# A change to a kernel

A Trainium2 kernel in raw Bass. Each change is traced through the code before it is run; then its result is given, and at the end why.

## The inputs

From the reference program:

~~~python
kernel_name = 'mk_decoder_preln_d1_seqx_r4_e64f81'
~~~

The reference program's inputs, by name, type and shape:

~~~text
x: float32 [8, 256, 512]
ctx_2048: float32 [8, 256, 512]
L0_attn_Wq: float32 [512, 512]
L0_attn_Wk: float32 [512, 128]
L0_attn_Wv: float32 [512, 128]
L0_attn_Wo: float32 [512, 512]
L0_xattn_ssm_kernel: float32 [32, 512]
L0_xattn_D: float32 [32]
L0_ffn_w_gate: float32 [2048, 512]
L0_ffn_w_up: float32 [2048, 512]
L0_ffn_w_down: float32 [512, 2048]
L0_ffn_subln_weight: float32 [2048]
~~~

## The kernel

This version passes the check below. Parts that the changes do not touch are left out, as marked.

~~~python
from contextlib import ExitStack
import concourse.bass as bass
from concourse import mybir
ALU = mybir.AluOpType
ACT = mybir.ActivationFunctionType
# ... lines 6 to 11 stand in the diff
TT = T // P
CK = C // P
HKV, G, DH = 4, 4, 32
HQ = HKV * G
NV = TT * HKV
H2, HD = 32, 8
L = C
LB = L // P
PAIRS = HD * (HD + 1) // 2
KROW = 640
FF = 2048
NT = B * TT
WCH = 12
LN_EPS, RMS_EPS, SUB_EPS, Q_EPS = 1e-5, 1.1920929e-07, 1e-6, 1e-5
RSQRT_GUESS = float(0x5F3759DF)
MAGIC = 12582912.0
def pair_at(i):
    return i * HD - i * (i - 1) // 2
class Signal:
    def __init__(self, sem, per):
        self.sem, self.per = sem, per
    def at(self, turn, n):
        return turn * self.per + n
def wait(eng, signal, turn, n):
    eng.wait_ge(signal.sem, signal.at(turn, n))
def apart(eng):
    eng.nop(nofuse=True)
def spread(ap, n):
    return ap[:, :, None].broadcast_to([ap.shape[0], ap.shape[1], n])
def attention(nc, ctx, m, x, ctxt, wq, wv, wo, ssm, dskip, wall, krows):
    def sb(name, shape, dt=F32):
# ... lines 43 to 48 stand in the diff
    ve1, rs1, ve4, rs4 = (sb(n, [P, TT]) for n in ("ve1", "rs1", "ve4", "rs4"))
# ... lines 50 to 77 stand in the diff
    s_bn2, s_mv2, s_ve4, s_rs4, s_xn2 = sig("s_bn2", 2), sig("s_mv2", 2), sig("s_ve4"), sig("s_rs4"), sig("s_xn2", 2)
    s_q2t, s_q2e = sig("s_q2t", 2), sig("s_q2e", 2)
# ... lines 80 to 88 stand in the diff
        sp.dma_start(wq_s[:], wq.rearrange("(k p) n -> p k n", p=P)).then_inc(d_wq.sem, 16)
        sp.dma_start(m.x[:, TT:, :], xv[:, TT:, :]).then_inc(d_x.sem, 16)
# ... lines 91 to 106 stand in the diff
        wait(sp, s_pv, B - 1, 2)
        big = m.big.rearrange("p (n d) -> p n d", d=T)
        for lo, hi, s in ((0, T // 2, m.d_c0), (T // 2, T, m.d_c)):
# ... lines 110 to 172 stand in the diff
            for bank, values, sig_ in ((SB, False, s_den), (OB, True, s_pv)):
                for gp in range(2):
                    for s in range(TT):
                        for kv in range(HKV):
                            mm = pe.matmul(bank[kv * DH:(kv + 1) * DH, gp, :],
                                           vo[:, s, kv * DH:(kv + 1) * DH] if values else m.ones[:, 0:DH],
                                           pt[:, s, kv, gp * C:(gp + 1) * C],
                                           start=(s == 0), stop=(s == TT - 1))
                    mm.then_inc(sig_.sem, 1)
        def project(i, first):
            if first:
                pe.wait_ge(d_wo.sem, 16)
            for t in range(TT):
                wait(pe, s_y, i, 2)
                for k in range(CK):
# ... lines 188 to 257 stand in the diff
                if t == 0 and has_prev:
                    wait(act, s_sso, i - 1, 2)
                elif t == 1:
                    wait(act, s_sso, i, 1)
                act.activation(osq[:], OB[:, t, :], ACT.Square, accum_out=sso[:, t:t + 1]
                               ).then_inc(s_sso.sem, 1)
        def weight_sums(i):
            for r in range(2):
# ... lines 266 to 288 stand in the diff
            return m.x[:, bass.ds(i * TT + t, 1), :].rearrange("p o c -> p (o c)")
        def layer_norm_stats(i, stats, mv, ve, bn, agg, var):
            apart(dve)
            for t in range(TT):
                nc.vector.bn_stats(stats[:, t, :], row(i, t)).then_inc(bn.sem, 1)
            for t in range(TT):
                wait(dve, bn, i, t + 1)
                apart(dve)
# ... lines 297 to 354 stand in the diff
            wait(dve, s_ro, i, 1)
            for t in range(TT):
                nc.vector.scalar_tensor_tensor(row(i, t), OB[:, t, :], ro[:, t:t + 1], row(i, t),
                                               ALU.mult, ALU.add).then_inc(s_x1.sem, 1)
            wait(dve, s_x1, i, 2)
            layer_norm_stats(i, stats2, mv2, ve4, s_bn2, s_mv2, s_ve4)
            wait(dve, s_rs4, i, 1)
            for t in range(TT):
                nc.vector.tensor_scalar(xn2[:, t, :], row(i, t), mv2[:, t, 0:1], rs4[:, t:t + 1],
                                        ALU.subtract, ALU.mult).then_inc(s_xn2.sem, 1)
        def weight_sums():
            dve.wait_ge(s_abs.sem, WCH)
            nc.vector.tensor_reduce(wsum[:], m.wabs.rearrange("p (w k) -> p w k", w=3), AX.X, ALU.add
                                    ).then_inc(c_sum.sem, 1)
        def weight_means():
            dve.wait_ge(c_tot.sem, 1)
            nc.vector.tensor_scalar(m.wmean[:], MB[:, 0, 0:3], 1.0 / (FF * C), Q_EPS, ALU.mult, ALU.max
                                    ).then_inc(c_mean.sem, 1)
            dve.wait_ge(c_mean.sem, 1)
# ... lines 374 to 422 stand in the diff
        pool.wait_ge(c_ident.sem, 1)
# ... lines 424 to 438 stand in the diff
    eng.dma_start(m.toep[r][:], bass.AP(krows.tensor, h * KROW, [[1, P], [1, L]])).then_inc(m.d_toep[r].sem, 16)
def context_products(nc, m, h, r):
    n_lb = LB * B
    c = m.big.rearrange("p (n d) -> p n d", n=n_lb)
    kv = m.kv[r].rearrange("p l (b s) -> p (l b) s", s=PAIRS)
    for i in range(HD):
        n = HD - i
        last = nc.gpsimd.tensor_tensor(kv[:, :, pair_at(i):pair_at(i) + n], c[:, :, bass.ds(h * HD + i, n)],
                                       c[:, :, bass.ds(h * HD + i, 1)].broadcast_to([P, n_lb, n]), ALU.mult)
    return last
def convolutions(pe, m, r):
    for lb in range(LB):
        for d in range(lb + 1):
            mm = pe.matmul(m.ps[:, LB * r + lb, 0:B * PAIRS], m.toep[r][:, d * P:(d + 1) * P],
                           m.kv[r][:, lb - d, :], start=(d == 0), stop=(d == lb))
    return mm
def convolve(nc, ctx, m, wall, krows):
    def sb(name, shape, dt=F32):
        return ctx.enter_context(nc.sbuf_tensor(name, shape, dt))
    def sig(name, per=1):
        return Signal(ctx.enter_context(nc.semaphore(name)), per)
    NB = LB * B
    qo = m.qo.rearrange("p l b n -> p (l b) n")
    ys = [sb(f"ys{r}", [P, LB, B * PAIRS]) for r in range(2)]
    z = [sb(f"z{r}", [P, NB, HD, HD]) for r in range(2)]
    d_wc = [sig("d_wc0"), sig("d_wc1")]
    s_ys, s_z, s_z0, s_red = (sig(n) for n in ("s_ys", "s_z", "s_z0", "s_red"))
    s_rnd, s_tern = sig("s_rnd"), sig("s_tern")
    PR = H2 // 2
    block = ctx.enter_context(nc.Block())
    def multiply_feature(eng, h, r, i):
        y = ys[r].rearrange("p l (b s) -> p (l b) s", s=PAIRS)
        n, at = HD - i, pair_at(i)
        last = eng.tensor_tensor(z[r][:, :, i:HD, i], y[:, :, at:at + n],
                                 qo[:, :, bass.ds(h * HD + i, 1)].broadcast_to([P, NB, n]), ALU.mult)
        if i < HD - 1:
            last = eng.tensor_tensor(z[r][:, :, i, i + 1:HD], y[:, :, at + 1:at + n],
                                     qo[:, :, bass.ds(h * HD + i + 1, n - 1)], ALU.mult)
        return last
    @block.sync
    def _(sp):
        def load_weights(n, r):
            sp.dma_start(m.wst[:, r, :], wall[bass.ds(n, 1)].rearrange("o p n -> (o p) n")
                         ).then_inc(d_wc[r].sem, 16)
        for r in range(2):
            load_weights(r, r)
        with sp.Fori(1, PR) as i:
            for r in range(2):
                sp.wait_ge(m.s_conv.sem, 2 * i + r - 1)
                load_toeplitz(sp, m, krows, 2 * i + r, r)
    @block.gpsimd
    def _(pool):
        def multiply(h, r, first=False):
            pool.wait_ge(s_ys.sem, h + 1)
            if not first:
                pool.wait_ge(s_red.sem, h - 1)
            multiply_feature(nc.gpsimd, h, r, 0).then_inc(s_z0.sem, 1)
        def turn(i, r, first=False):
            h = 2 * i + r
            pool.wait_ge(m.s_conv.sem, h - 1)
            context_products(nc, m, h, r).then_inc(m.s_kv.sem, 1)
            multiply(h - 2, r, first)
        for r in range(2):
            turn(1, r, first=True)
        with pool.Fori(2, PR) as i:
            for r in range(2):
                turn(i, r)
# ... lines 506 to 508 left out
    def _(pe):
# ... lines 510 to 514 left out
        with pe.Fori(1, PR) as i:
# ... lines 516 to 519 left out
    def _(act):
        def empty(r, conv_count):
            act.wait_ge(m.s_conv.sem, conv_count)
            act.copy(ys[r][:], m.ps[:, 4 * r:4 * r + 4, 0:B * PAIRS]).then_inc(s_ys.sem, 1)
# ... lines 524 to 526 left out
        def round_chunk(n, r):
            act.activation(m.wst[:, r, :], m.wst[:, r, :], ACT.Identity, bias=m.magic[:, 0:1],
                           scale=m.wscale[:, bass.ds(n, 1)]).then_inc(s_rnd.sem, 1)
        def sign_chunk(n, r):
            act.activation(m.wt[:, bass.ds(n, 1), :].rearrange("p o n -> p (o n)"), m.wst[:, r, :], ACT.Sign,
# ... lines 532 to 538 left out
        with act.Fori(1, 6) as i:
            for r in range(2):
                act.wait_ge(s_tern.sem, 2 * i + r - 1)
                act.dma_start(m.wst[:, r, :], wall[bass.ds(2 * i + r, 1)].rearrange("o p n -> (o p) n")
# ... lines 543 to 555 left out
    def _(dve):
        def multiply(h, r, count):
            dve.wait_ge(s_ys.sem, count)
            for i in range(1, HD):
                last = multiply_feature(nc.vector, h, r, i)
            last.then_inc(s_z.sem, 1)
        def add_up(h, r, count):
# ... lines 563 to 565 left out
            nc.vector.tensor_reduce(qo[:, :, bass.ds(h * HD, HD)], z[r][:], AX.X, ALU.add).then_inc(s_red.sem, 1)
# ... lines 567 to 575 left out
def ffn(nc, ctx, m, g, out):
    def sb(name, shape, dt=F32):
        return ctx.enter_context(nc.sbuf_tensor(name, shape, dt))
    def two(name, shape, dt=F32):
        return [sb(f"{name}{r}", shape, dt) for r in range(2)]
    def sig(name, per=1):
        return Signal(ctx.enter_context(nc.semaphore("f_" + name)), per)
    IC = FF // C
    FK = FF // P
    gate_w, up_w = m.wt[:, 0:4, :], m.wt[:, 4:8, :]
    down_w = m.wt[:, 8:12, :].rearrange("p a (b n) -> p (a b) n", n=C)
    qo = m.qo.rearrange("p l b n -> p l (b n)")
    gb = sb("gb", [P, FF])
    identb = sb("identb", [P, P], BF16)
    half, w3 = sb("fhalf", [P, 1]), sb("w3", [P, 1])
    conv_part = sb("conv_part", [P, LB, P])
    st, mv, ve, rs = sb("st", [P, 6]), sb("mv3", [P, 2]), sb("ve", [P, 1]), sb("rs", [P, 1])
    xn, xq32, xq = sb("xn3", [P, C]), sb("xq32", [P, C]), two("xq", [P, C], BF16)
# ... lines 594 to 602 left out
    cc, sm, var, r4, cr, mb, bm, rb, qs = (sb(n, [P, 1]) for n in (
# ... lines 604 to 606 left out
    GB, UB, TB, NB, DB = m.ps[:, 0:2, :], m.ps[:, 2:4, :], m.ps[:, 4, :], m.ps[:, 5:7, :], m.ps[:, 7, :]
    tbb = TB.bitcast(BF16)
    nbb = NB.rearrange("p a b -> p (a b)").bitcast(BF16)
    d_g, c_ident, c_half, c_w3 = (sig(n) for n in ("g_in", "ident", "half", "w3"))
    s_turned, s_x2, s_bn, s_mv, s_ve, s_rs, s_xn = (sig(n) for n in (
# ... lines 612 to 624 left out
        turn(0, 0, after=False, last=False)
        turn(1, 1, last=False)
        turn(2, 0, stored=False)
        turn(3, 1, stored=False)
# ... lines 629 to 634 left out
    def _(sp):
        def place(t):
            sp.dma_start(conv_part[:], qo[:, :, bass.ds(t * P, P)]).then_inc(d_place.sem, 16)
        def place_next(t):
            wait(sp, s_turned, t - 1, 1)
            place(t)
        def store(t, r):
            wait(sp, s_fin, t, 1)
            sp.dma_start(outv[bass.ds(t, 1)].rearrange("o p c -> (o p) c"), ot[r][:]).then_inc(d_o[r].sem, 16)
        place(2)
        sp.dma_start(gb[:], g.rearrange("(o n) -> o n", o=1).broadcast_to([P, FF])).then_inc(d_g.sem, 16)
# ... lines 646 to 654 left out
        for r in range(2):
            sp.wait_ge(d_o[r].sem, 16 * NT // 2)
    @block.tensor
    def _(pe):
        def turn_conv_part(t, part=conv_part):
# ... lines 660 to 662 left out
            for k in range(LB):
                mm = pe.transpose(TB[:, k * P:(k + 1) * P], part[:, k, :], m.ident[:])
            mm.then_inc(s_turned.sem, 1)
        def turn_rows(t, r, behind=True):
# ... lines 667 to 669 left out
            for k in range(CK):
                mm = pe.transpose(tbb[:, k * P:(k + 1) * P], xq[r][:, k * P:(k + 1) * P], identb[:])
            mm.then_inc(s_xqt.sem, 1)
        def turn_act(t, r, first=False):
# ... lines 674 to 676 left out
            for k in range(FK):
                mm = pe.transpose(nbb[:, k * P:(k + 1) * P], act8[r][:, k * P:(k + 1) * P], identb[:])
            mm.then_inc(s_a8t.sem, 1)
        def down(t, first=False):
            if not first:
                wait(pe, s_fin, t - 1, 1)
            for k in range(FK):
                if k % (FK // 2) == 0:
                    wait(pe, s_a8e, t, k // (FK // 2) + 1)
                mm = pe.matmul(DB, act8t[:, k, :], down_w[:, k, :], start=(k == 0), stop=(k == FK - 1))
            mm.then_inc(s_dn.sem, 1)
        def turn(t, r, after=True, last=True, rows=True, more=True, stored=True, pair=None):
            wait(pe, s_xqe, t, 1)
            for n in range(IC):
                if n >= 2:
                    wait(pe, s_a, t, n - 1)
                elif after:
                    wait(pe, s_a, t - 1, n + 3)
                for bank, wt, s in ((GB, gate_w, s_g), (UB, up_w, s_u)):
                    for k in range(CK):
                        mm = pe.matmul(bank[:, n % 2, :], xqt[r][:, k, :], wt[:, k, n * C:(n + 1) * C],
                                       start=(k == 0), stop=(k == CK - 1))
                    mm.then_inc(s.sem, 1)
                if n == 0 and rows:
                    turn_conv_part(t + 2)
                if n == 1 and last:
                    turn_act(t - 2, r, first=not stored and r == 0)
                if n == 2 and more:
                    turn_rows(t + 1, 1 - r, behind=rows)
            if last:
                down(t - 2, first=not stored and r == 0)
        pe.wait_ge(c_ident.sem, 2)
# ... lines 709 to 717 left out
    def _(act):
        def relu(t, n):
# ... lines 720 to 722 left out
            act.activation(r2[n % 2][:], rl[n % 2][:], ACT.Square).then_inc(s_r2.sem, 1)
        def square(t, n, after=True):
# ... lines 725 to 730 left out
            act.activation(asq[:], a[n % 2][:], ACT.Square, accum_out=ss[:, n:n + 1]).then_inc(s_as.sem, 1)
        def rows_out(t, r):
            wait(act, s_xqt, t, 1)
            act.copy(xqt[r].rearrange("p k t -> p (k t)"), tbb[:, 0:C]).then_inc(s_xqe.sem, 1)
        def quantise(t, r):
            wait(act, s_qs, t, 1)
            act.activation(act32, act_w[r], ACT.Identity, bias=m.magic[:, 0:1], scale=qs[:]).then_inc(s_a32.sem, 1)
        def turn(t, r, after=True, last=True, rows=True, more=True, stored=True, pair=None):
            relu(t, 0)
            relu(t, 1)
            square(t, 0, after)
            relu(t, 2)
            square(t, 1)
            if more:
                rows_out(t + 1, 1 - r)
            relu(t, 3)
            square(t, 2)
            if after:
                quantise(t - 1, 1 - r)
            square(t, 3)
# ... lines 751 to 754 left out
    def _(dve):
        def row(t):
            return m.x[:, bass.ds(t, 1), :].rearrange("p o c -> p (o c)")
        def rows_x2(t):
            wait(dve, s_turned, t, 1)
            nc.vector.tensor_tensor(row(t), TB, row(t), ALU.add).then_inc(s_x2.sem, 1)
        def rows_stats(t):
            wait(dve, s_x2, t, 1)
            apart(dve)
            nc.vector.bn_stats(st[:], row(t)).then_inc(s_bn.sem, 1)
# ... lines 765 to 768 left out
        def rows_var(t):
            wait(dve, s_mv, t, 1)
            nc.vector.tensor_scalar(ve[:], mv[:, 1:2], LN_EPS, None, ALU.add).then_inc(s_ve.sem, 1)
        def rows_norm(t):
            wait(dve, s_rs, t, 1)
            nc.vector.tensor_scalar(xn[:], row(t), mv[:, 0:1], rs[:], ALU.subtract, ALU.mult).then_inc(s_xn.sem, 1)
        def rows_greatest(t):
            wait(dve, s_xn, t, 1)
            nc.vector.tensor_reduce(mx[:], xn[:], AX.X, ALU.max, apply_absolute_value=True).then_inc(s_mx.sem, 1)
        def rows_scale(t):
# ... lines 779 to 781 left out
            nc.vector.reciprocal(rc[:], cl[:]).then_inc(s_rc.sem, 1)
            nc.vector.tensor_scalar(cx[:], cl[:], 1.0 / 127.0, None, ALU.mult).then_inc(s_cx.sem, 1)
            wait(dve, s_rc, t, 1)
            nc.vector.tensor_scalar(s127[:], rc[:], 127.0, None, ALU.mult).then_inc(s_s127.sem, 1)
            wait(dve, s_cx, t, 1)
            nc.vector.tensor_scalar(cx2[:], cx[:], cx[:], w3[:], ALU.mult, ALU.mult).then_inc(s_cx2.sem, 1)
        def rows_int(t, r):
            wait(dve, s_s127, t, 1)
            nc.vector.tensor_scalar(xq32[:], xn[:], s127[:], MAGIC, ALU.mult, ALU.add).then_inc(s_x32.sem, 1)
            wait(dve, s_cx2, t, 1)
            nc.vector.tensor_scalar(cf_all[:, bass.ds(t, 1)], cx2[:], cx[:], None, ALU.mult).then_inc(s_cf.sem, 1)
            wait(dve, s_x32, t, 1)
            nc.vector.tensor_scalar(xq[r][:], xq32[:], -MAGIC, None, ALU.add).then_inc(s_xq.sem, 1)
        def chunk(t, n, after=True):
# ... lines 796 to 806 left out
        def scale(t, r):
# ... lines 808 to 839 left out
        def turn(t, r, after=True, last=True, rows=True, more=True, stored=True, pair=None):
            chunk(t, 0, after)
            if rows:
                rows_x2(t + 2)
            if after:
                greatest(t - 1, 3, 1 - r)
            if rows:
                rows_stats(t + 2)
            chunk(t, 1, after)
            if after:
                scale(t - 1, 1 - r)
            if rows:
                rows_mean(t + 2)
            if after:
                scale_b(t - 1, 1 - r)
            if rows:
                rows_var(t + 2)
            greatest(t, 0, r)
            if last:
                act_out(t - 2, 0)
            chunk(t, 2)
            if last:
                act_out(t - 2, 1)
            greatest(t, 1, r)
            if rows:
                rows_norm(t + 2)
            chunk(t, 3)
            if rows:
                rows_greatest(t + 2)
                rows_scale(t + 2)
            greatest(t, 2, r)
            if rows:
                rows_int(t + 2, r)
            if last:
                final(t - 2, r, pair - 1 if stored else None)
# ... lines 875 to 898 left out
    def _(pool):
        def power(out, var, ready, done, t):
            wait(pool, ready, t, 1)
            nc.gpsimd.tensor_tensor(out[:], var[:], half[:], ALU.pow).then_inc(done.sem, 1)
# ... lines 903 to 910 left out
        def turn(t, r, after=True, last=True, rows=True, more=True, stored=True, pair=None):
            weigh(t, 0, r)
            if after:
                power(r4, var, s_var, s_r4, t - 1)
            weigh(t, 1, r)
            if rows:
                power(rs, ve, s_ve, s_rs, t + 2)
            weigh(t, 2, r)
            weigh(t, 3, r)
            if after:
                integers(t - 1, 1 - r)
# ... lines 922 to 934 left out
def decoder_layer(nc, x, ctxt, wq, wv, wo, ssm, dskip, wall, g, out):
    krows = nc.dram_tensor("krows", (H2, KROW), F32, kind="Internal").ap()
    with ExitStack() as ctx:
        def sb(name, shape, dt=F32):
            return ctx.enter_context(nc.sbuf_tensor(name, shape, dt))
        m = Memory()
        m.x = sb("x_all", [P, NT, C])
        m.qo = sb("qo", [P, LB, B, T])
        m.big = sb("big", [P, 8192])[:]
        m.ident, m.ones = sb("ident", [P, P]), sb("ones", [P, P])
        m.magic = sb("magic", [P, 2])
        m.wabs, m.wscale, m.wmean = sb("wabs", [P, WCH]), sb("wscale", [P, WCH]), sb("wmean", [P, 3])
        m.ps = ctx.enter_context(nc.psum_tensor("ps", [P, 8, 512], F32))
        m.toep = [sb(f"toep{r}", [P, L]) for r in range(2)]
        m.kv = [sb(f"kv{r}", [P, LB, B * PAIRS]) for r in range(2)]
# ... lines 950 to 983 left out
~~~

## The check

Each version is built for the chip and then run in the instruction-level simulator with its race detector on. The run must end, and the outputs must be finite and agree with the reference within bounds. A version can fail by a data race, a semaphore race, a deadlock, NaN or inf, wrong values, a read of memory that it has not written, or a refusal by the build. The simulator fills memory that was never written with NaN and refuses most reads of bytes that still belong to an earlier tile.

## Change 1, to the kernel above

~~~diff
--- before.py
+++ after.py
@@ -6,6 +6,7 @@
 AX = mybir.AxisListType
 BF16 = mybir.dt.bfloat16
 F32 = mybir.dt.float32
+F32R = mybir.dt.float32r
 I32 = mybir.dt.int32
 P = 128
 B, T, C = 8, 256, 512
@@ -43,6 +44,7 @@
         return ctx.enter_context(nc.sbuf_tensor(name, shape, dt))
     def sig(name, per=1):
         return Signal(ctx.enter_context(nc.semaphore(name)), per)
+    NH = NV + TT * HQ
     wq_s, wv_s, wo_s = sb("wq_s", [P, CK, C]), sb("wv_s", [P, CK, P]), sb("wo_s", [P, CK, C])
     stats, mv = sb("stats", [P, TT, 6]), sb("mv", [P, TT, 2])
     stats2, mv2 = sb("stats2", [P, TT, 6]), sb("mv2", [P, TT, 2])
@@ -50,28 +52,32 @@
     sso, ve3, ro = (sb(n, [P, TT]) for n in ("sso", "ve3", "ro"))
     xn, xt = sb("xn", [P, TT, C]), sb("xt", [P, CK, T])
     xn2 = sb("xn2", [P, TT, C])
-    sq = sb("sq", [P, TT * (HQ + HKV) * DH])
-    ssq, ve2, rqk = (sb(n, [P, TT * (HQ + HKV)]) for n in ("ssq", "ve2", "rqk"))
+    sq = sb("sq", [P, NH * DH])
+    ssq, ve2, rqk, nt = (sb(n, [P, NH]) for n in ("ssq", "ve2", "rqk", "nt"))
+    kscale = sb("kscale", [P, NV])
     qn, vn = sb("qn", [P, TT, C]), sb("vn", [P, TT, P])
-    qt, kt = sb("qt", [P, G, T]), sb("kt", [P, HKV, T])
+    qpart = [m.kv[r].rearrange("p l n -> p (l n)")[:, 0:G * T] for r in range(2)]
+    qx = sb("qx", [P, HKV, G * T])
+    kparts = sb("kparts", [P, NV, 2, 2, DH])
+    kx = sb("kx", [P, HKV, T])
     vo = sb("vo", [P, TT, P])
     pt = m.big.rearrange("p (s k n) -> p s k n", s=TT, k=HKV)
-    rden, yt = sb("rden", [P, G * T]), sb("yt", [P, G, T])
-    nt = sb("nt", [P, TT * (HQ + HKV)])
+    yt = sb("yt", [P, G, T])
     osq = sb("osq", [P, C])
-    half = sb("half", [P, TT * (HQ + HKV)])
+    half = sb("half", [P, TT])
     wsum, wrec = sb("wsum", [P, 3]), sb("wrec", [P, 3])
     kp, dk = sb("kp", [H2, KROW]), sb("dk", [H2, 1])
     wst = m.wst
     SB, MB, OB, TB = m.ps[:, 0:2, :], m.ps[:, 2:4, :], m.ps[:, 4:6, :], m.ps[:, 6:8, :]
     d_wv, d_wq, d_wo, d_x0, d_x = (sig(n) for n in ("d_wv", "d_wq", "d_wo", "d_x0", "d_x"))
     d_k, d_kp = sig("d_k"), sig("d_kp")
-    c_ident, c_half, c_ones, c_pad, c_kp, c_kt = (sig(n) for n in
-                                                        ("c_ident", "c_half", "c_ones", "c_pad", "c_kp", "c_kt"))
+    d_qx = [sig(f"d_qx{kv}", 4 * 16) for kv in range(HKV)]
+    c_ident, c_half, c_ones, c_pad, c_kp = (sig(n) for n in ("c_ident", "c_half", "c_ones", "c_pad", "c_kp"))
     s_bn1, s_mv1, s_ve1, s_rs1, s_xn = sig("s_bn1", 2), sig("s_mv1", 2), sig("s_ve1"), sig("s_rs1"), sig("s_xn", 2)
     s_xt, s_xte, s_q, s_v = sig("s_xt", 2), sig("s_xte", 2), sig("s_q", 2), sig("s_v")
-    s_sq, s_vn, s_ssq, s_ve2, s_nr = sig("s_sq", 3), sig("s_vn"), sig("s_ssq", 2), sig("s_ve2", 2), sig("s_nr", 22)
-    s_qn, s_qt, s_ktp, s_qte, s_kte = sig("s_qn", 2), sig("s_qt", 2), sig("s_ktp"), sig("s_qte", 2), sig("s_kte")
+    s_sq, s_vn, s_khi, s_klo = sig("s_sq", 3), sig("s_vn"), sig("s_khi"), sig("s_klo")
+    s_ssq, s_ve2, s_nr, s_qn, s_ks = sig("s_ssq"), sig("s_ve2"), sig("s_nr", 11), sig("s_qn", 2), sig("s_ks")
+    s_qt, s_qhi, s_qlo, s_kt, s_kx = sig("s_qt", 2), sig("s_qhi", 2), sig("s_qlo", 2), sig("s_kt", 2), sig("s_kx", 2)
     s_sc, s_e, s_vo, s_den, s_pv = sig("s_sc", 16), sig("s_e", 16), sig("s_vo"), sig("s_den", 2), sig("s_pv", 2)
     s_rd, s_y, s_wo = sig("s_rd", 2), sig("s_y", 2), sig("s_wo", 2)
     s_sso, s_ve3, s_ro, s_x1 = sig("s_sso", 2), sig("s_ve3"), sig("s_ro"), sig("s_x1", 2)
@@ -80,9 +86,18 @@
     d_ws = [sig("d_ws0"), sig("d_ws1")]
     s_abs = sig("s_abs", 2)
     c_sum, c_tot, c_mean, c_scale = (sig(n) for n in ("c_sum", "c_tot", "c_mean", "c_scale"))
+    def score(n):
+        return n // 4, n // 2 % 2, n % 2
     block = ctx.enter_context(nc.Block())
     @block.sync
     def _(sp):
+        def spread_q(i):
+            wait(sp, s_qhi, i, 2)
+            wait(sp, s_qlo, i, 2)
+            for kv in range(HKV):
+                for row in range(4):
+                    sp.dma_start(qx[row * DH:(row + 1) * DH, kv, :], qpart[row % 2][kv * DH:(kv + 1) * DH, :]
+                                 ).then_inc(d_qx[kv].sem, 16)
         xv = x.rearrange("b (t p) c -> p (b t) c", p=P)
         sp.dma_start(m.x[:, 0:TT, :], xv[:, 0:TT, :]).then_inc(d_x0.sem, 16)
         sp.dma_start(wv_s[:], wv.rearrange("(k p) n -> p k n", p=P)).then_inc(d_wv.sem, 16)
@@ -91,16 +106,20 @@
         sp.dma_start(wo_s[:], wo.rearrange("(k p) n -> p k n", p=P)).then_inc(d_wo.sem, 16)
         sp.dma_start(kp[:, P - 1:P - 1 + L], ssm).then_inc(d_k.sem, 16)
         sp.dma_start(dk[:], dskip.rearrange("(h o) -> h o", o=1)).then_inc(d_k.sem, 16)
+        spread_q(0)
         sp.wait_ge(c_kp.sem, 1)
         sp.wait_ge(c_pad.sem, 2)
         sp.dma_start(krows[:, :], kp[:]).then_inc(d_kp.sem, 16)
         for r in range(2):
             sp.dma_start(wst[:, r, :], wall[r]).then_inc(d_ws[r].sem, 16)
-        with sp.Fori(2, 7) as i:
+        spread_q(1)
+        with sp.Fori(2, B - 1) as i:
+            spread_q(i)
             for r in range(2):
                 wait(sp, s_abs, i - 2, r + 1)
                 sp.dma_start(wst[:, r, :], wall[bass.ds((i - 1) * 2 + r, 1)].rearrange("o p n -> (o p) n")
                              ).then_inc(d_ws[r].sem, 16)
+        spread_q(B - 1)
         sp.wait_ge(d_kp.sem, 16)
         for r in range(2):
             load_toeplitz(sp, m, krows, r, r)
@@ -110,63 +129,56 @@
             sp.dma_start(big[:, :, lo:hi], ctxt[:, :, lo:hi]).then_inc(s.sem, 16)
     @block.tensor
     def _(pe):
-        def a_front(i, first):
-            for t in range(TT):
-                wait(pe, s_xn, i, t + 1)
-                if not first:
-                    if isinstance(i, int) and i == 1:
-                        wait(pe, s_qte, 0, 2)
-                    else:
-                        wait(pe, s_q2e, i - 2, t + 1)
-                for k in range(CK):
-                    mm = pe.transpose(TB[:, t, k * P:(k + 1) * P], xn[:, t, k * P:(k + 1) * P], m.ident[:])
-                mm.then_inc(s_xt.sem, 1)
-        def a_qv(i, first):
-            wait(pe, s_xte, i, 2)
-            if first:
-                pe.wait_ge(d_wv.sem, 16)
-            for t in range(TT):
-                for k in range(CK):
-                    mm = pe.matmul(TB[:, 0, t * P:(t + 1) * P], xt[:, k, t * P:(t + 1) * P], wv_s[:, k, :],
-                                   start=(k == 0), stop=(k == CK - 1))
-            mm.then_inc(s_v.sem, 1)
-            if first:
-                pe.wait_ge(d_wq.sem, 16)
-            for t in range(TT):
-                for k in range(CK):
-                    mm = pe.matmul(MB[:, t, :], xt[:, k, t * P:(t + 1) * P], wq_s[:, k, :],
-                                   start=(k == 0), stop=(k == CK - 1))
+        def x_transpose(i, t):
+            wait(pe, s_xn, i, t + 1)
+            for k in range(CK):
+                mm = pe.transpose(TB[:, t, k * P:(k + 1) * P], xn[:, t, k * P:(k + 1) * P], m.ident[:])
+            mm.then_inc(s_xt.sem, 1)
+        def v(i, t):
+            wait(pe, s_xte, i, t + 1)
+            for k in range(CK):
+                mm = pe.matmul(TB[:, 0, t * P:(t + 1) * P], xt[:, k, t * P:(t + 1) * P], wv_s[:, k, :],
+                               start=(k == 0), stop=(k == CK - 1))
+            if t == TT - 1:
+                mm.then_inc(s_v.sem, 1)
+        def q(i, t, k):
+            mm = pe.matmul(MB[:, t, :], xt[:, k, t * P:(t + 1) * P], wq_s[:, k, :],
+                           start=(k == 0), stop=(k == CK - 1))
+            if k == CK - 1:
                 mm.then_inc(s_q.sem, 1)
-        def a_back(i):
+        def qk_transpose(i, after=True):
+            wait(pe, s_klo, i, 1)
             for t in range(TT):
                 wait(pe, s_qn, i, t + 1)
-                if t == 0:
-                    wait(pe, s_vn, i, 1)
+                if after:
+                    wait(pe, s_q2e, i - 2, t + 1)
                 for k in range(CK):
                     mm = pe.transpose(TB[:, t, k * P:(k + 1) * P], qn[:, t, k * P:(k + 1) * P], m.ident[:])
                 mm.then_inc(s_qt.sem, 1)
-            for t in range(TT):
-                mm = pe.transpose(MB[:, 0, t * P:(t + 1) * P], vn[:, t, :], m.ident[:])
-            mm.then_inc(s_ktp.sem, 1)
-        def scores(i):
-            wait(pe, s_qte, i, 2)
-            wait(pe, s_kte, i, 1)
-            for n in range(16):
-                s, gp, kv = n // 8, n // 4 % 2, n % 4
-                if n >= 2:
-                    wait(pe, s_e, i, n - 1)
-                pe.matmul(SB[:, n % 2, :], kt[:, kv, s * P:(s + 1) * P], qt[:, 2 * gp:2 * gp + 2, :],
-                          start=True, stop=True).then_inc(s_sc.sem, 1)
-        def q2_transpose(i, has_next=True):
-            for t in range(TT):
-                wait(pe, s_xn2, i, t + 1)
-                if has_next:
-                    wait(pe, s_qte, i + 1, t + 1)
-                else:
-                    wait(pe, s_q2e, i - 1, t + 1)
-                for k in range(CK):
-                    mm = pe.transpose(TB[:, t, k * P:(k + 1) * P], xn2[:, t, k * P:(k + 1) * P], m.ident[:])
-                mm.then_inc(s_q2t.sem, 1)
+            for kv in range(HKV):
+                for t in range(TT):
+                    mm = pe.transpose(MB[:, kv // 2, (kv % 2 * TT + t) * P:(kv % 2 * TT + t + 1) * P],
+                                      kparts[:, t * HKV + kv, :, :, :].rearrange("p a b d -> p (a b d)"), m.ident[:])
+                if kv % 2 == 1:
+                    mm.then_inc(s_kt.sem, 1)
+        def scores(i, n):
+            kv, s, gp = score(n)
+            if n % 4 == 0:
+                wait(pe, d_qx[kv], i, 4 * 16)
+            if n % 8 == 0:
+                wait(pe, s_kx, i, n // 8 + 1)
+            if n >= 2:
+                wait(pe, s_e, i, n - 1)
+            pe.matmul(SB[:, n % 2, :], kx[:, kv, s * P:(s + 1) * P].bitcast(F32R),
+                      qx[:, kv, gp * C:(gp + 1) * C].bitcast(F32R), start=True, stop=True).then_inc(s_sc.sem, 1)
+        def q2_transpose(i, t, has_next=True):
+            wait(pe, s_xn2, i, t + 1)
+            if has_next:
+                wait(pe, s_klo, i + 2, 1)
+                wait(pe, s_vn, i + 2, 1)
+            for k in range(CK):
+                mm = pe.transpose(TB[:, t, k * P:(k + 1) * P], xn2[:, t, k * P:(k + 1) * P], m.ident[:])
+            mm.then_inc(s_q2t.sem, 1)
         def pv(i):
             wait(pe, s_e, i, 16)
             wait(pe, s_vo, i, 1)
@@ -188,70 +200,92 @@
                     mm = pe.matmul(OB[:, t, :], yt[:, k, t * P:(t + 1) * P], wo_s[:, k, :],
                                    start=(k == 0), stop=(k == CK - 1))
                 mm.then_inc(s_wo.sem, 1)
-        def weight_sums():
-            pe.wait_ge(c_sum.sem, 1)
-            pe.matmul(MB[:, 0, 0:3], m.ones[:], wsum[:], start=True, stop=True).then_inc(c_tot.sem, 1)
-        def turn(i, has_prev=True, has_next=True):
-            scores(i)
-            if has_prev:
-                q2_transpose(i - 1)
-            if has_next:
-                a_front(i + 1, False)
-            else:
-                weight_sums()
+        def turn(i, has_prev=True, has_next=True, sums=True, rows=True):
+            scores(i, 0)
+            scores(i, 1)
+            for t in range(TT):
+                if has_next:
+                    x_transpose(i + 1, t)
+                scores(i, 2 + t)
+            for t in range(TT):
+                if has_next:
+                    v(i + 1, t)
+                scores(i, 4 + t)
+            for n in range(TT * CK):
+                if has_next:
+                    q(i + 1, n // CK, n % CK)
+                scores(i, 6 + n)
+            for t in range(TT):
+                if has_prev:
+                    q2_transpose(i - 1, t, has_next)
+                scores(i, 14 + t)
             pv(i)
             if has_next:
-                a_qv(i + 1, False)
+                qk_transpose(i + 1, after=has_prev)
+            else:
+                pe.wait_ge(c_sum.sem, 1)
+                pe.matmul(MB[:, 0, 0:3], m.ones[:], wsum[:], start=True, stop=True).then_inc(c_tot.sem, 1)
             project(i, not has_prev)
-            if has_next:
-                a_back(i + 1)
         pe.wait_ge(c_ident.sem, 2)
-        a_front(0, True)
-        a_qv(0, True)
-        a_back(0)
+        for t in range(TT):
+            x_transpose(0, t)
+        pe.wait_ge(d_wv.sem, 16)
+        for t in range(TT):
+            v(0, t)
+        pe.wait_ge(d_wq.sem, 16)
+        for n in range(TT * CK):
+            q(0, n // CK, n % CK)
+        qk_transpose(0, after=False)
         turn(0, has_prev=False)
-        with pe.Fori(1, B - 1) as i:
+        with pe.Fori(1, B - 2) as i:
             turn(i)
+        turn(B - 2)
         turn(B - 1, has_next=False)
         pe.wait_ge(m.d_toep[0].sem, 16)
         pe.wait_ge(m.s_kv.sem, 1)
         pe.wait_ge(c_mean.sem, 1)
         convolutions(pe, m, 0).then_inc(m.s_conv.sem, 1)
-        q2_transpose(B - 1, has_next=False)
+        for t in range(TT):
+            wait(pe, s_q2e, B - 2, t + 1)
+            q2_transpose(B - 1, t, has_next=False)
     @block.scalar
     def _(act):
-        def a_front(i, sums=None):
-            for t in range(TT):
-                wait(act, s_xt, i, t + 1)
-                act.copy(xt[:, :, t * P:(t + 1) * P], TB[:, t, :].rearrange("p (k t) -> p k t", k=CK)
-                         ).then_inc(s_xte.sem, 1)
-            if sums is not None:
-                weight_sums(sums)
+        def x_out(i, t):
+            wait(act, s_xt, i, t + 1)
+            act.copy(xt[:, :, t * P:(t + 1) * P], TB[:, t, :].rearrange("p (k t) -> p k t", k=CK)
+                     ).then_inc(s_xte.sem, 1)
+        def v_out(i):
+            v = TB[:, 0, 0:TT * P]
             wait(act, s_v, i, 1)
-            act.activation(sq[:, 0:TT * P], TB[:, 0, 0:TT * P], ACT.Square).then_inc(s_sq.sem, 1)
-            act.copy(vn.rearrange("p t n -> p (t n)"), TB[:, 0, 0:TT * P]).then_inc(s_vn.sem, 1)
-            for t in range(TT):
-                wait(act, s_q, i, t + 1)
-                act.activation(sq[:, TT * P + t * C:TT * P + (t + 1) * C], MB[:, t, :], ACT.Square
-                               ).then_inc(s_sq.sem, 1)
-        def a_back(i):
-            wait(act, s_ktp, i, 1)
-            for kv in range(HKV):
-                r = slice(kv * DH, (kv + 1) * DH)
-                last = act.copy(kt[r, kv, :], MB[r, 0, 0:T])
-            last.then_inc(s_kte.sem, 1)
-        def exponentials(i):
-            for n in range(16):
-                s, gp, kv = n // 8, n // 4 % 2, n % 4
-                wait(act, s_sc, i, n + 1)
-                c = s * HKV + kv
-                act.activation(pt[:, s, kv, gp * C:(gp + 1) * C], SB[:, n % 2, :],
-                               ACT.Exp, scale=rqk[:, c:c + 1]).then_inc(s_e.sem, 1)
-        def q2_out(i):
-            for t in range(TT):
-                wait(act, s_q2t, i, t + 1)
-                act.copy(m.qo.rearrange("p l b n -> p l (b n)")[:, :, bass.ds(i * T + t * P, P)],
-                         TB[:, t, :].rearrange("p (k t) -> p k t", k=CK)).then_inc(s_q2e.sem, 1)
+            act.activation(sq[:, 0:TT * P], v, ACT.Square).then_inc(s_sq.sem, 1)
+            act.copy(kparts[:, :, 0, :, :].bitcast(F32R),
+                     v.rearrange("p (n d) -> p n d", d=DH)[:, :, None, :].broadcast_to([P, NV, 2, DH])
+                     ).then_inc(s_khi.sem, 1)
+            act.copy(vn.rearrange("p t n -> p (t n)"), v).then_inc(s_vn.sem, 1)
+        def q_square(i, t):
+            wait(act, s_q, i, t + 1)
+            act.activation(sq[:, TT * P + t * C:TT * P + (t + 1) * C], MB[:, t, :], ACT.Square).then_inc(s_sq.sem, 1)
+        def qk_out(i):
+            for t in range(TT):
+                wait(act, s_qt, i, t + 1)
+                act.copy(qpart[0].rearrange("p (g t) -> p g t", g=G)[:, :, t * P:(t + 1) * P].bitcast(F32R),
+                         TB[:, t, :].rearrange("p (k t) -> p k t", k=CK)).then_inc(s_qhi.sem, 1)
+            for h in range(2):
+                wait(act, s_kt, i, h + 1)
+                act.copy(kx[:, 2 * h:2 * h + 2, :].rearrange("p k t -> p (k t)").bitcast(F32R), MB[:, h, :]
+                         ).then_inc(s_kx.sem, 1)
+        def exponential(i, n):
+            kv, s, gp = score(n)
+            if n == 0:
+                wait(act, s_ks, i, 1)
+            wait(act, s_sc, i, n + 1)
+            c = s * HKV + kv
+            act.activation(pt[:, s, kv, gp * C:(gp + 1) * C], SB[:, n % 2, :],
+                           ACT.Exp, scale=kscale[:, c:c + 1]).then_inc(s_e.sem, 1)
+        def q2_out(i, t):
+            wait(act, s_q2t, i, t + 1)
+            act.copy(m.qo.rearrange("p l b n -> p l (b n)")[:, :, bass.ds(i * T + t * P, P)],
+                     TB[:, t, :].rearrange("p (k t) -> p k t", k=CK)).then_inc(s_q2e.sem, 1)
         def project(i, has_prev):
             for t in range(TT):
                 wait(act, s_wo, i, t + 1)
@@ -266,23 +300,46 @@
                 act.wait_ge(d_ws[r].sem, i * 16)
                 act.activation(wst[:, r, :], wst[:, r, :], ACT.Abs,
                                accum_out=m.wabs[:, bass.ds((i - 1) * 2 + r, 1)]).then_inc(s_abs.sem, 1)
-        def turn(i, has_prev=True, has_next=True, middle=False):
-            exponentials(i)
-            if has_prev:
-                q2_out(i - 1)
+        def turn(i, has_prev=True, has_next=True, sums=True, rows=True):
+            exponential(i, 0)
+            exponential(i, 1)
+            for t in range(TT):
+                if has_next:
+                    x_out(i + 1, t)
+                exponential(i, 2 + t)
+            exponential(i, 4)
             if has_next:
-                a_front(i + 1, sums=i if middle else None)
+                v_out(i + 1)
+            for n in range(5, 10):
+                exponential(i, n)
+            if has_next:
+                q_square(i + 1, 0)
+            for n in range(10, 14):
+                exponential(i, n)
+            if has_next:
+                q_square(i + 1, 1)
+            for t in range(TT):
+                if has_prev:
+                    q2_out(i - 1, t)
+                exponential(i, 14 + t)
+            if has_next:
+                if sums:
+                    weight_sums(i)
+                qk_out(i + 1)
             project(i, has_prev)
-            if has_next:
-                a_back(i + 1)
-        a_front(0)
-        act.wait_ge(c_kt.sem, 1)
-        a_back(0)
-        turn(0, has_prev=False)
-        with act.Fori(1, B - 1) as i:
-            turn(i, middle=True)
+        for t in range(TT):
+            x_out(0, t)
+        v_out(0)
+        for t in range(TT):
+            q_square(0, t)
+        qk_out(0)
+        turn(0, has_prev=False, sums=False)
+        with act.Fori(1, B - 2) as i:
+            turn(i)
+        turn(B - 2)
         turn(B - 1, has_next=False)
-        q2_out(B - 1)
+        for t in range(TT):
+            q2_out(B - 1, t)
     @block.vector
     def _(dve):
         def row(i, t):
@@ -297,58 +354,65 @@
                 nc.vector.bn_aggr(mv[:, t, :], stats[:, t, :]).then_inc(agg.sem, 1)
             wait(dve, agg, i, 2)
             nc.vector.tensor_scalar(ve[:], mv[:, :, 1], LN_EPS, None, ALU.add).then_inc(var.sem, 1)
-        def a_front(i):
+        def rows_in(i, first=False):
             layer_norm_stats(i, stats, mv, ve1, s_bn1, s_mv1, s_ve1)
             wait(dve, s_rs1, i, 1)
             for t in range(TT):
+                if not first:
+                    wait(dve, s_xt, i - 1, t + 1)
                 nc.vector.tensor_scalar(xn[:, t, :], row(i, t), mv[:, t, 0:1], rs1[:, t:t + 1],
                                         ALU.subtract, ALU.mult).then_inc(s_xn.sem, 1)
-        def a_mid(i, first=False):
-            for part, (lo, hi) in enumerate(((0, NV + HQ), (NV + HQ, NV + 2 * HQ))):
-                v, n, r = ve2[:, lo:hi], nt[:, lo:hi], rqk[:, lo:hi]
-                wait(dve, s_sq, i, part + 2)
-                nc.vector.tensor_reduce(ssq[:, lo:hi], sq[:, lo * DH:hi * DH].rearrange("p (n d) -> p n d", d=DH),
-                                        AX.X, ALU.add).then_inc(s_ssq.sem, 1)
-                wait(dve, s_ssq, i, part + 1)
-                nc.vector.tensor_scalar(v, ssq[:, lo:hi], 1.0 / DH, RMS_EPS, ALU.mult, ALU.add
-                                        ).then_inc(s_ve2.sem, 1)
-                wait(dve, s_ve2, i, part + 1)
-                at = 11 * part
-                nc.vector.tensor_scalar(n.bitcast(I32), v.bitcast(I32), 1, None, ALU.logical_shift_right
-                                        ).then_inc(s_nr.sem, 1)
-                wait(dve, s_nr, i, at + 1)
-                if not first:
-                    wait(dve, s_e, i - 1, 16)
-                nc.vector.tensor_scalar(r.bitcast(I32), n.bitcast(I32), -1.0, RSQRT_GUESS, ALU.mult, ALU.add
-                                        ).then_inc(s_nr.sem, 1)
-                for k in range(3):
-                    wait(dve, s_nr, i, at + 3 * k + 2)
-                    nc.vector.tensor_tensor(n, r, r, ALU.mult).then_inc(s_nr.sem, 1)
-                    wait(dve, s_nr, i, at + 3 * k + 3)
-                    nc.vector.scalar_tensor_tensor(n, n, -0.5, v, ALU.mult, ALU.mult).then_inc(s_nr.sem, 1)
-                    wait(dve, s_nr, i, at + 3 * k + 4)
-                    nc.vector.scalar_tensor_tensor(r, n, 1.5, r, ALU.add, ALU.mult).then_inc(s_nr.sem, 1)
-                wait(dve, s_nr, i, at + 11)
-                nc.vector.tensor_tensor(qn[:, part, :].rearrange("p (h d) -> p h d", d=DH),
-                                        MB[:, part, :].rearrange("p (h d) -> p h d", d=DH),
-                                        spread(rqk[:, NV + part * HQ:NV + (part + 1) * HQ], DH), ALU.mult
+        def k_low(i):
+            wait(dve, s_khi, i, 1)
+            nc.vector.tensor_tensor(kparts[:, :, 1, :, :].bitcast(F32R),
+                                    TB[:, 0, 0:TT * P].rearrange("p (n d) -> p n d", d=DH)[:, :, None, :]
+                                    .broadcast_to([P, NV, 2, DH]),
+                                    kparts[:, :, 0, :, :], ALU.subtract).then_inc(s_klo.sem, 1)
+        def qk_norms(i, first=False):
+            wait(dve, s_sq, i, 3)
+            nc.vector.tensor_reduce(ssq[:], sq.rearrange("p (n d) -> p n d", d=DH), AX.X, ALU.add
+                                    ).then_inc(s_ssq.sem, 1)
+            wait(dve, s_ssq, i, 1)
+            nc.vector.tensor_scalar(ve2[:], ssq[:], 1.0 / DH, RMS_EPS, ALU.mult, ALU.add).then_inc(s_ve2.sem, 1)
+            wait(dve, s_ve2, i, 1)
+            nc.vector.tensor_scalar(nt[:].bitcast(I32), ve2[:].bitcast(I32), 1, None, ALU.logical_shift_right
+                                    ).then_inc(s_nr.sem, 1)
+            wait(dve, s_nr, i, 1)
+            nc.vector.tensor_scalar(rqk[:].bitcast(I32), nt[:].bitcast(I32), -1.0, RSQRT_GUESS, ALU.mult, ALU.add
+                                    ).then_inc(s_nr.sem, 1)
+            for k in range(3):
+                wait(dve, s_nr, i, 3 * k + 2)
+                nc.vector.tensor_tensor(nt[:], rqk[:], rqk[:], ALU.mult).then_inc(s_nr.sem, 1)
+                wait(dve, s_nr, i, 3 * k + 3)
+                nc.vector.scalar_tensor_tensor(nt[:], nt[:], -0.5, ve2[:], ALU.mult, ALU.mult).then_inc(s_nr.sem, 1)
+                wait(dve, s_nr, i, 3 * k + 4)
+                nc.vector.scalar_tensor_tensor(rqk[:], nt[:], 1.5, rqk[:], ALU.add, ALU.mult).then_inc(s_nr.sem, 1)
+            wait(dve, s_nr, i, 11)
+            for t in range(TT):
+                nc.vector.tensor_tensor(qn[:, t, :].rearrange("p (h d) -> p h d", d=DH),
+                                        MB[:, t, :].rearrange("p (h d) -> p h d", d=DH),
+                                        spread(rqk[:, NV + t * HQ:NV + (t + 1) * HQ], DH), ALU.mult
                                         ).then_inc(s_qn.sem, 1)
-        def a_back(i):
-            for t in range(TT):
-                wait(dve, s_qt, i, t + 1)
-                nc.vector.tensor_copy(qt[:, :, t * P:(t + 1) * P], TB[:, t, :].rearrange("p (k t) -> p k t", k=CK)
-                                      ).then_inc(s_qte.sem, 1)
-        def head_norm(i, first):
+            if not first:
+                wait(dve, s_e, i - 1, 16)
+            nc.vector.tensor_scalar(kscale[:], rqk[:, 0:NV], 1.0, None, ALU.mult).then_inc(s_ks.sem, 1)
+        def q_low(i):
+            for t in range(TT):
+                low, high = (qp.rearrange("p (g t) -> p g t", g=G)[:, :, t * P:(t + 1) * P]
+                             for qp in (qpart[1], qpart[0]))
+                wait(dve, s_qhi, i, t + 1)
+                nc.vector.tensor_tensor(low.bitcast(F32R), TB[:, t, :].rearrange("p (k t) -> p k t", k=CK), high,
+                                        ALU.subtract).then_inc(s_qlo.sem, 1)
+        def head_norm(i):
+            y = yt.rearrange("p g t -> p (g t)")
             for gp in range(2):
                 wait(dve, s_den, i, gp + 1)
-                if gp == 0 and not first:
-                    wait(dve, s_y, i - 1, 2)
-                nc.vector.reciprocal(rden[:, gp * C:(gp + 1) * C], SB[:, gp, :]).then_inc(s_rd.sem, 1)
+                nc.vector.reciprocal(y[:, gp * C:(gp + 1) * C], SB[:, gp, :]).then_inc(s_rd.sem, 1)
             for gp in range(2):
                 wait(dve, s_pv, i, gp + 1)
                 wait(dve, s_rd, i, gp + 1)
-                nc.vector.tensor_tensor(yt[:, 2 * gp:2 * gp + 2, :].rearrange("p g t -> p (g t)"), OB[:, gp, :],
-                                        rden[:, gp * C:(gp + 1) * C], ALU.mult).then_inc(s_y.sem, 1)
+                nc.vector.tensor_tensor(y[:, gp * C:(gp + 1) * C], OB[:, gp, :], y[:, gp * C:(gp + 1) * C], ALU.mult
+                                        ).then_inc(s_y.sem, 1)
         def residual(i):
             wait(dve, s_sso, i, 2)
             nc.vector.tensor_scalar(ve3[:], sso[:], 1.0 / C, RMS_EPS, ALU.mult, ALU.add).then_inc(s_ve3.sem, 1)
@@ -374,49 +438,56 @@
             nc.vector.reciprocal(wrec[:], m.wmean[:]).then_inc(c_scale.sem, 1)
             dve.wait_ge(c_scale.sem, 1)
             nc.vector.tensor_copy(m.wscale.rearrange("p (w k) -> p w k", w=3), spread(wrec[:], WCH // 3))
-        def turn(i, has_next=True, first=False):
+        def turn(i, has_prev=True, has_next=True, sums=True, rows=True):
             if has_next:
-                a_front(i + 1)
+                k_low(i + 1)
+                if rows:
+                    rows_in(i + 2)
+                qk_norms(i + 1)
             else:
                 weight_sums()
-            head_norm(i, first)
-            if not has_next:
+            head_norm(i)
+            if has_next:
+                q_low(i + 1)
+            else:
                 weight_means()
-            if has_next:
-                a_mid(i + 1)
-                a_back(i + 1)
             residual(i)
         nc.vector.memset(half[:], -0.5).then_inc(c_half.sem, 1)
         nc.vector.memset(m.ones[:], 1.0).then_inc(c_ones.sem, 1)
-        nc.vector.memset(kt[:], 0.0).then_inc(c_kt.sem, 1)
         nc.vector.memset(m.magic[:, 0:1], MAGIC).then_inc(c_ones.sem, 1)
         nc.vector.memset(m.magic[:, 1:2], -MAGIC).then_inc(c_ones.sem, 1)
         nc.vector.memset(kp[:, 0:P - 1], 0.0).then_inc(c_pad.sem, 1)
         nc.vector.memset(kp[:, P - 1 + L:KROW], 0.0).then_inc(c_pad.sem, 1)
         dve.wait_ge(d_x0.sem, 16)
-        a_front(0)
-        a_mid(0, first=True)
-        a_back(0)
+        rows_in(0, first=True)
+        k_low(0)
+        dve.wait_ge(d_x.sem, 16)
+        rows_in(1)
+        qk_norms(0, first=True)
+        q_low(0)
         dve.wait_ge(d_k.sem, 32)
         nc.vector.tensor_tensor(kp[:, P - 1:P], kp[:, P - 1:P], dk[:], ALU.add).then_inc(c_kp.sem, 1)
-        dve.wait_ge(d_x.sem, 16)
-        turn(0, first=True)
-        with dve.Fori(1, B - 1) as i:
+        turn(0, has_prev=False)
+        with dve.Fori(1, B - 2) as i:
             turn(i)
+        turn(B - 2, rows=False)
         turn(B - 1, has_next=False)
     @block.gpsimd
     def _(pool):
         def power(out, var, signal_in, signal_out, i):
             wait(pool, signal_in, i, 1)
-            nc.gpsimd.tensor_tensor(out[:], var[:], half[:, 0:var.shape[1]], ALU.pow).then_inc(signal_out.sem, 1)
-        def a(i, first=False):
-            power(rs1, ve1, s_ve1, s_rs1, i)
+            nc.gpsimd.tensor_tensor(out[:], var[:], half[:], ALU.pow).then_inc(signal_out.sem, 1)
+        def values(i, first=False):
             wait(pool, s_vn, i, 1)
             if not first:
                 wait(pool, s_pv, i - 1, 2)
             apart(pool)
             nc.gpsimd.tensor_copy(vo[:], vn[:]).then_inc(s_vo.sem, 1)
-        def b(i):
+        def turn(i, has_next=True, rows=True):
+            if rows:
+                power(rs1, ve1, s_ve1, s_rs1, i + 2)
+            if has_next:
+                values(i + 1)
             power(ro, ve3, s_ve3, s_ro, i)
             power(rs4, ve4, s_ve4, s_rs4, i)
         nc.gpsimd.memset(m.ident[:], 0.0).then_inc(c_ident.sem, 1)
@@ -424,15 +495,16 @@
         nc.gpsimd.affine_select(out=m.ident[:], in_=m.ident[:], compare_op=ALU.not_equal, fill=1.0, base=0,
                                 pattern=[[-1, P]], channel_multiplier=1).then_inc(c_ident.sem, 1)
         pool.wait_ge(c_half.sem, 1)
-        a(0, first=True)
-        a(1)
-        b(0)
-        with pool.Fori(1, B - 1) as i:
-            a(i + 1)
-            b(i)
+        power(rs1, ve1, s_ve1, s_rs1, 0)
+        power(rs1, ve1, s_ve1, s_rs1, 1)
+        values(0, first=True)
+        turn(0)
+        with pool.Fori(1, B - 2) as i:
+            turn(i)
+        turn(B - 2, rows=False)
         pool.wait_ge(m.d_c0.sem, 16)
         context_products(nc, m, 0, 0).then_inc(m.s_kv.sem, 1)
-        b(B - 1)
+        turn(B - 1, has_next=False, rows=False)
         context_products(nc, m, 1, 1).then_inc(m.s_kv.sem, 1)
         pool.wait_ge(m.d_c.sem, 16)
 def load_toeplitz(eng, m, krows, h, r):
~~~

### Trace

1. Hunks in order.
   - F32R is added. NH = 40. Added buffers: nt moved, kscale, qx, kparts, kx. qpart becomes a view of `m.kv[r]`. qt, kt and rden go.
   - Semaphores: d_qx[4] with per 64, plus s_khi, s_klo, s_ks, s_qhi, s_qlo, s_kt and s_kx.
   - SP: spread_q(i), 16 copies per turn from qpart into qx.
   - PE: x_transpose, v, q and q2_transpose are interleaved between score matmuls, so v(i+1) and q(i+1) now come before pv(i). Scores become F32R with K = 128.
   - ACT: the same interleave. v_out writes sq, kparts high half and vn; qk_out writes qpart[0] and kx.
   - DVE: rows_in runs two batches ahead; also k_low, one qk_norms, q_low, and head_norm in place in yt.
   - Pool: rs1 two batches ahead; values(i+1) copies vn to vo before ro(i) and rs4(i).

2. Space. Shared: x, qo and big 98304; ident and ones 1024; small ones 116; toep 4096; kv 9216; wst 16384; together 129140 bytes. Attention buffers come to about 76156, of which qx is 16384. The total is about 205300 against about 208 KiB, if wt is not live yet, and the earlier version would not fit with it live either. The allocations of wst and wt are left out. qpart needs 1024 elements and `m.kv[r]` has 4·8·36 = 1152. No overflow is seen.

3. Do the split products line up? kparts rows after transposing are high, high, low, low in blocks of 32. qx rows take `qpart[row % 2]`: high, low, high, low. The sum is all four products of (high+low)(high+low). The column of kparts is `t * HKV + kv`, and kscale uses `s * HKV + kv`. `score(n)` covers 4·2·2 = 16 cases once each. The values agree.

4. Could spread_q counts mix turns? spread_q(i+1) waits for s_qhi(i+1), which follows qk_transpose(i+1), issued on PE after all scores(i) and their `wait(pe, d_qx[kv], i, 4 * 16)`. So d_qx[kv] stands at exactly 64(i+1) before the next increments begin. The same chain protects qpart and qx from overwriting. kv[0] is rewritten by context_products only after m.d_c0, which follows `wait(sp, s_pv, B - 1, 2)`.

5. TB banks. x_transpose(i+1) overwrites what qk_out(i) and q_low(i) read; both precede spread_q(i), hence scores(i, 0). v(i+1, 0) waits for x_out of bank 0. q2_transpose(i-1) waits for s_klo(i+1) and s_vn(i+1). qk_transpose(1, after=False) has no s_vn wait, but s_qn(1) follows s_sq = 3 per turn, whose ACT instruction stands behind the vn copy; the Trainium skill calls the ScalarE queue strict FIFO, and the passing code already signals only the last of four kt copies. That leaves no hole in TB.

6. MB and SB. q(i+1, t=0) enters bank 0 after scores(i, 0) waited for s_kx 1. q(i+1, t=1) enters bank 1 after scores(i, 8) waited for s_kx 2, since n = 4 follows scores 9. K transposes wait for both s_qn. SB is free for scores(i+1) because project(i) waits for s_y. OB is free for pv(i+1) because q2_transpose(i) waited for s_xn2(i), which follows residual(i).

7. Deadlock? Middle turn i = 3: x_transpose(4) needs xn(4) from DVE turn 2; k_low(4) needs v_out(4), after exponential 4; rows_in(5) needs rs1(5), first in Pool turn 3, and s_xt(4), early in PE turn 3; pv(3) needs vo(3) from Pool turn 2. Last turn: rows_in is off at B-2, values is off at B-1. No cycle is found.

8. vn has one buffer. ACT writes it by `act.copy(vn.rearrange("p t n -> p (t n)"), v)` and Pool reads it by `nc.gpsimd.tensor_copy(vo[:], vn[:]).then_inc(s_vo.sem, 1)`. What stops ACT writing vn(i+1) before Pool has finished reading vn(i)? Before, ACT waited for s_v(i+1), whose matmuls stood after pv(i) on PE, and pv(i) has `wait(pe, s_vo, i, 1)`. Now v(i+1, 1) stands before scores(i, 5), ahead of pv(i). That ordering is gone.

9. Search for another path, i = 0. v_out(1) on ACT waits only for s_v(1), behind exponentials 0 to 4 of turn 0. s_v(1) follows x_transpose(1), which waits for s_xn(1), from rows_in(1), which waits for s_rs1(1). Pool issues power(rs1, 1) before `values(0, first=True)`, so this path does not include the copy. scores(0, ·) wait for d_qx, s_kx and s_e, which come from SP and ACT; q_low(0) and qk_norms(0) wait for nothing from Pool beyond rs1 and c_ident. No s_vo wait occurs before pv(0). So the vn(0) read and the vn(1) write are unordered.

10. Middle trip, i = 3. values(3) sits in Pool turn 2, waiting for s_vn(3) and s_pv(2, 2), after rs1(4). ACT writes vn(4) in turn 3 after exponential 4. PE runs qk_transpose(3), project(2), scores(3, 0..4), v(4); these need s_klo, s_qn, s_q2e(1), s_y(2), s_xn(4), d_qx(3), s_kx(3). q_low(3) and qk_norms(3) precede residual(2) on DVE, so `wait(dve, s_ro, i, 1)`, the first tie to Pool behind values(3), is not on the path. q2_transpose(2), which would bring s_xn2(2), comes only before scores 14. The gap exists every turn; the last write is vn(B-1) in turn B-2.

11. Other reused buffers. sq(i+1) and kparts(i+1) are written after s_v(i+1), and PE passed s_qn(i) and qk_transpose(i) by then. xt is rewritten after s_xt(i+1), behind q(i) on PE. yt is rewritten after s_den(i), behind project(i-1). rqk is decoupled from the exponentials by kscale, which waits for s_e(i-1, 16). These hold.

12. New operands: F32R outputs from ACT and DVE stay 4 bytes wide, legal for PSUM reads and SBUF writes; the F32 copies into qx carry values already rounded. A stricter builder rule on DMA-fed F32R is not stated by the Trainium skill. Weighing: the certain fault in the printed lines is the unordered vn pair between ACT and Pool. In practice the copy would usually finish early and the values be right, but a detector that asks for an ordering should report it in the first turn. The forecast is a data race on vn.

Verdict before the run: it fails with a data race (chance of passing: 10 in 100).

### Result

The version failed with a data race.

~~~text
PsumBankConflict: PSUM bank conflict (core 0): DVE READ(ps) and the earlier Activation READ(ps) both use PSUM bank 6, partitions 0-31, and nothing orders them: the earlier instruction is Activation instruction #5 and engine DVE is only synchronized with Activation instructions through #4.
Prior Instruction I-838 : ACT TensorCopy out=[dt.float32@vn_set:[[256, 128], [1, 256]]] in=[dt.float32@ps_set+3072:[[4096, 128], [1, 256]]]  update:S[s_vn]++1
Current Instruction I-1199 : DVE TensorTensor wait:S[s_khi]>=1 out=[dt.float32r@kparts_set+64:[[1024, 128], [128, 8], [1, 64]]] in=[dt.float32@ps_set+3072:[[4096, 128], [32, 8], [0, 2], [1, 32]], dt.float32@kparts_set:[[1024, 128], [128, 8], [1, 64]]] op=AluOpType.subtract  update:S[s_klo]++1
~~~

## Trying a fix

The earlier instruction, Activation #5, is the vn copy in `v_out`; it reads `TB[:, 0]`, PSUM bank 6. The current DVE one is the subtraction in `k_low`, reading the same bank. It waits only for s_khi, which Activation #4, the high-half copy, raises just before #5. Both only read, but the Trainium skill counts two engines' reads of one bank and quadrant as a collision. The change's new `k_low` wait set it off. Step 5 ordered only later TB writes. The repair here orders `k_low` after `v_out`'s last bank 6 read; waiting for s_vn does that and covers #4 by queue order. The separate vn race of steps 8 to 10 is still open: the next copy into vn must wait for s_vo of the previous turn.

~~~diff
--- before.py
+++ after.py
@@ -255,5 +255,5 @@
             act.copy(xt[:, :, t * P:(t + 1) * P], TB[:, t, :].rearrange("p (k t) -> p k t", k=CK)
                      ).then_inc(s_xte.sem, 1)
-        def v_out(i):
+        def v_out(i, first=False):
             v = TB[:, 0, 0:TT * P]
             wait(act, s_v, i, 1)
@@ -262,4 +262,6 @@
                      v.rearrange("p (n d) -> p n d", d=DH)[:, :, None, :].broadcast_to([P, NV, 2, DH])
                      ).then_inc(s_khi.sem, 1)
+            if not first:
+                wait(act, s_vo, i - 1, 1)
             act.copy(vn.rearrange("p t n -> p (t n)"), v).then_inc(s_vn.sem, 1)
         def q_square(i, t):
@@ -330,5 +332,5 @@
         for t in range(TT):
             x_out(0, t)
-        v_out(0)
+        v_out(0, first=True)
         for t in range(TT):
             q_square(0, t)
@@ -364,5 +366,5 @@
                                         ALU.subtract, ALU.mult).then_inc(s_xn.sem, 1)
         def k_low(i):
-            wait(dve, s_khi, i, 1)
+            wait(dve, s_vn, i, 1)
             nc.vector.tensor_tensor(kparts[:, :, 1, :, :].bitcast(F32R),
                                     TB[:, 0, 0:TT * P].rearrange("p (n d) -> p n d", d=DH)[:, :, None, :]
~~~

`k_low` now starts after all three ACT reads of bank 6, and `q_low` already waits per bank for s_qhi. The new s_vo wait in ACT turn i needs `values(i)`, whose inputs s_vn(i) and s_pv(i-1) belong to earlier work, so no cycle closes. Both counts stay one per turn. What remains is a fault hidden so far: a bound on values from F32R scores. The other bank pairs traced are ordered. Chance of passing: 77 in 100.

The patched version passed the check.

The patch with both new waits passes the check (not run on a chip). The wait for s_vn cures the reported fault by ordering `k_low` after the vn copy. No run tested either wait alone, and no run reported the vn race; the need for the s_vo wait rests on the code. Now nothing waits for s_khi, and `wait(pe, s_vn, i + 2, 1)` in `q2_transpose` is redundant, since s_klo implies it.

## Why change 1 failed

The rule is the PSUM page of the Trainium skill: two engines' accesses to one bank and quadrant must be ordered, reads against reads included. Before the change only ACT read the values in that bank, so its queue order was enough. On a chip: the skill measured `PSUM_COLLISION`, status 1004 and wrong data for overlapping ScalarE and VectorE reads. s_khi releases DVE just as the vn copy is next on ACT, so overlap is likely (not run).

The trace in hindsight. The outcome was reached by a wrong cause: the trace blamed vn, the message names bank 6. Step 5 is false: "That leaves no hole in TB". It tested PE overwrites of TB, but never the DVE read in `k_low` against the ACT vn copy. The forecast in step 12 is false, though the vn pair is unordered as it says: the unordered bank 6 reads are what was reported, at `k_low(0)` before `turn(0)`.

Steps 8 to 10 decided the forecast. Their path holds when recounted, and the patched version closes it with `wait(act, s_vo, i - 1, 1)`; no run shows that race reported. The space total in step 2 recounts to 205296 bytes, and the build accepted it.

To carry over. When a change gives a second engine an access to a PSUM bank, list every instruction of the first engine on the same bank and quadrant, reads included, and check that each is ordered before or after the new access. A wait for the instruction that produces the operand does not order the ones behind it in that engine's queue.
